# A change to a kernel

A Trainium2 kernel in raw Bass for eight cores. Each change is traced through the code before it is run; then its result is given, and at the end why.

## The inputs

From the reference program:

~~~python
kernel_name = 'mk_sandwich_d1_jaxref_1024_f1374e'
def setup_inputs(seed: int = 0):
    np.random.seed(seed)
    _w = jnp.asarray
    def _L0_attn_setup():
        import math
        import jax, jax.numpy as jnp
        import numpy as np
        D_MODEL = 1024
        N_HEADS = 16
        D_K = D_MODEL // N_HEADS
        EPS = 1e-06
        def _kernel_feats(data, P):
            norm = 1.0 / math.sqrt(math.sqrt(D_K))
            proj = jnp.einsum('bhnd,fd->bhnf', data * norm, P)
            return jax.nn.relu(proj) + 1e-06
        key = jax.random.key(seed)
        ks = jax.random.split(key, 10)
        B, N = (4, 8192)
        s = 1.0 / math.sqrt(D_MODEL)
        inp = {'x': jax.random.normal(ks[0], (B, N, D_MODEL), jnp.float32), 'Wq': jax.random.normal(ks[1], (D_MODEL, D_MODEL), jnp.float32) * s, 'bq': jnp.zeros((D_MODEL,), jnp.float32), 'Wk': jax.random.normal(ks[2], (D_MODEL, D_MODEL), jnp.float32) * s, 'bk': jnp.zeros((D_MODEL,), jnp.float32), 'Wv': jax.random.normal(ks[3], (D_MODEL, D_MODEL), jnp.float32) * s, 'bv': jnp.zeros((D_MODEL,), jnp.float32), 'Wo': jax.random.normal(ks[4], (D_MODEL, D_MODEL), jnp.float32) * s, 'bo': jnp.zeros((D_MODEL,), jnp.float32), 'P': jax.random.normal(ks[5], (D_K, D_K), jnp.float32)}
        return inp
    _L0_attn_in = _L0_attn_setup()
    def _L0_ffn_setup():
        import jax, jax.numpy as jnp
        import numpy as np
        MANT_BITS = 8
        _PWL_X = jnp.linspace(-4.0, 4.0, 33, dtype=jnp.float32)
        _PWL_Y = 0.5 * _PWL_X * (1.0 + jax.lax.erf(_PWL_X / jnp.sqrt(jnp.float32(2.0))))
        def float2fix(x, mantissa_bits):
            s = jnp.float32(2.0 ** mantissa_bits)
            q = jnp.round(x * s) / s
            return x + jax.lax.stop_gradient(q - x)
        def pwlin_gelu_basic(x, mantissa_bits_in, mantissa_bits_out):
            xq = float2fix(x, mantissa_bits_in)
            y = jnp.interp(xq, _PWL_X, _PWL_Y)
            y = jnp.where(xq > 4.0, xq, jnp.where(xq < -4.0, jnp.float32(0.0), y))
            return float2fix(y, mantissa_bits_out)
        key = jax.random.key(seed)
        k_x, k_w1, k_b1, k_w2, k_b2 = jax.random.split(key, 5)
        dim, ff_dim = (1024, 4096)
        B, S = (32, 512)
        sc1 = 1.0 / np.sqrt(dim)
        sc2 = 1.0 / np.sqrt(ff_dim)
        return {'x': jax.random.normal(k_x, (B, S, dim), dtype=jnp.float32), 'w1': jax.random.uniform(k_w1, (dim, ff_dim), jnp.float32, -sc1, sc1), 'b1': jax.random.uniform(k_b1, (ff_dim,), jnp.float32, -sc1, sc1), 'w2': jax.random.uniform(k_w2, (ff_dim, dim), jnp.float32, -sc2, sc2), 'b2': jax.random.uniform(k_b2, (dim,), jnp.float32, -sc2, sc2)}
    _L0_ffn_in = _L0_ffn_setup()
    _d = {
        "L0_attn_x": _L0_attn_in["x"],
        "L0_attn_Wq": _L0_attn_in["Wq"],
        "L0_attn_bq": _L0_attn_in["bq"],
        "L0_attn_Wk": _L0_attn_in["Wk"],
        "L0_attn_bk": _L0_attn_in["bk"],
        "L0_attn_Wv": _L0_attn_in["Wv"],
        "L0_attn_bv": _L0_attn_in["bv"],
        "L0_attn_Wo": _L0_attn_in["Wo"],
        "L0_attn_bo": _L0_attn_in["bo"],
        "L0_attn_P": _L0_attn_in["P"],
        "L0_ffn_w1": _L0_ffn_in["w1"],
        "L0_ffn_b1": _L0_ffn_in["b1"],
        "L0_ffn_w2": _L0_ffn_in["w2"],
        "L0_ffn_b2": _L0_ffn_in["b2"],
    }
    _x0 = _d["L0_attn_x"]
    _d["L0_attn_x"] = jax.random.normal(jax.random.fold_in(jax.random.key(seed), 1), (32, 2048, 1024), dtype=_x0.dtype)
    del _x0
    return _d
~~~

## The kernel

This version passes the check below. Parts that the changes do not touch are left out, as marked.

~~~python
import contextlib
import numpy as np
import ml_dtypes
import concourse.bass as bass
import concourse.mybir as mybir
from concourse.bass_utils import run_bass_kernel_spmd
F32 = mybir.dt.float32
BF16 = mybir.dt.bfloat16
I32 = mybir.dt.int32
AF = mybir.ActivationFunctionType
ALU = mybir.AluOpType
BFNP = ml_dtypes.bfloat16
B, N, D, H, DK, FF = 32, 2048, 1024, 16, 64, 4096
NCORES = 8
BCORE = B // NCORES
NT = BCORE * N // 128
NBLK = NT // 2
NQ = 8
LAG = 3
CNORM = float(DK ** -0.25)
EPS_LN = 1e-5
EPS_ATT = 1e-6
MAGIC = 49152.0
class Prog:
    ENGS = ("T", "V", "S", "G", "Y")
    def __init__(self, nc, es):
        self.nc, self.es = nc, es
        self.sem, self.count = {}, {}
        self.ops = {e: [] for e in self.ENGS}
        self.seen = {e: {} for e in self.ENGS}
        for e in ("T", "V", "S", "G"):
            self.semaphore(e)
    def semaphore(self, name):
        if name not in self.sem:
            self.sem[name] = self.es.enter_context(self.nc.semaphore("s_" + name))
            self.count[name] = 0
        return self.sem[name]
    def emit(self, eng, fn, waits, sig, step, own):
        sem = self.semaphore(sig) if sig else None
# ... lines 40 to 53 left out
        def run(h):
            for s, v in (todo[:-1] if own else todo):
                h.wait_ge(s, v)
            ins = fn(h)
            if own and todo:
                ins.wait_op(todo[-1][0], todo[-1][1], "sem-ge")
            if sem is not None:
                ins.then_inc(sem, step)
        self.ops[eng].append(run)
        return tok
    def V(self, fn, *waits, own=True):
        return self.emit("V", fn, waits, "V", 1, own)
    def S(self, fn, *waits, own=True):
        return self.emit("S", fn, waits, "S", 1, own)
    def G(self, fn, *waits):
        return self.emit("G", fn, waits, "G", 1, True)
    def T(self, fn, *waits, sig=False):
        return self.emit("T", fn, waits, "T" if sig else None, 1, False)
    def dma(self, eng, sig, out, in_, *waits):
        return self.emit(eng, lambda h: h.dma_start(out=out, in_=in_), waits, sig, 16, False)
    def done(self, eng, sig):
        n = self.count[sig]
        s = self.sem[sig]
        self.ops[eng].append(lambda h: h.wait_ge(s, n))
def build_program():
    nc = bass.Bass("TRN2", target_bir_lowering=False)
    def inp(name, shape, dt=F32):
        return nc.dram_tensor(name, shape, dt, kind="ExternalInput").ap()
# ... lines 82 to 87 left out
    w2_d = inp("w2_d", [FF, D])
    pbd_d = inp("pbd_d", [128, 128])
    bk_d = inp("bk_d", [128, 8])
    bq_d = inp("bq_d", [128, 8])
    bvb_d = inp("bvb_d", [128, D])
    b1_d = inp("b1_d", [128, 32])
    bo3_d = inp("bo3_d", [3, D])
    b23_d = inp("b23_d", [3, D])
    msk3_d = inp("msk3_d", [3, 2])
    sel_d = inp("sel_d", [48, D], BF16)
    idb_d = inp("idb_d", [128, 128], BF16)
    mskb_d = inp("mskb_d", [128, 128], BF16)
    msk16_d = inp("msk16_d", [128, 128], BF16)
    yout = nc.dram_tensor("yout", [BCORE, N, D], F32, kind="ExternalOutput").ap()
    qscr = nc.dram_tensor("qscr", [NBLK, 128, 8, 256], BF16).ap()
    mscr = nc.dram_tensor("mscr", [BCORE, 128, 8 * D], BF16).ap()
    w2scr = nc.dram_tensor("w2scr", [128, 32 * D], BF16).ap()
# ... lines 105 to 107 left out
    with es:
        p = Prog(nc, es)
        base = 16512
        KB = 1024
        def sb(name, kb, cols, dt):
            off = base + int(kb * KB)
            return nc.alloc_sbuf_tensor_at(name, [128, cols], dt, offset=off, align_bytes=32)[:]
# ... lines 115 to 138 left out
        mst = [sb(f"mst{i}", k, D, BF16) for i, k in enumerate((192.5, 194.5, 136, 138, 140, 142))]
        mskb = sb("mskb", 196.5, 128, BF16)
        msk16 = sb("msk16", 196.75, 128, BF16).rearrange("p (c j) -> p c j", j=16)
        pbf = sb("pbf", 197, 128, F32)
        pbb = sb("pbb", 197.5, 128, BF16)
        bqn = sb("bqn", 197.75, 8, F32)
        msk3 = sb("msk3", 197.875, 4, F32)
        bkn = sb("bkn", 198, 8, F32)
        bkx = sb("bkx", 184.25, D, F32)
        bo3 = sb("bo3", 188.5, D, F32)
        b23 = sb("b23", 192.5, D, F32)
        msb = sb("msb", 64, 8 * D, BF16)
        w2r = [sb(f"w2r{i}", k, 2 * D, BF16) for i, k in enumerate((80, 84, 88, 92, 190.5, 194.5))]
        y0b = [sb(f"y0b{i}", 96 + 4 * i, D, F32) for i in range(2)]
        y1b = [sb(f"y1b{i}", 104 + 4 * i, D, F32) for i in range(2)]
        rr = [sb(f"rr{i}", 112 + 4 * i, D, F32) for i in range(2)]
        kbuf = [sb(f"kbuf{i}", 120 + 4 * i, D, I32) for i in range(2)]
        jbi = [sb(f"jbi{i}", 148 + 4 * i, D, I32) for i in range(2)]
        jbf = [a.bitcast(F32) for a in jbi]
        segb = sb("segb", 172.25, D, I32)
        qf = [sb(f"qf{i}", k, 8 * 256, BF16).rearrange("p (c j) -> p c j", j=256)
              for i, k in enumerate((176.25, 164))]
# ... lines 161 to 164 left out
        hilo = sb("hilo", 147, 256, BF16)
        yb = [sb(f"yb{i}", k, D, BF16) for i, k in enumerate((184.25, 186.25, 188.5))]
        sel = sb("sel", 198.5, D, BF16)
        b2row = sb("b2row", 200.5, D, BF16)
        junk = sb("junk", 202.5, D, BF16)
        idb = sb("idb", 204.5, 128, BF16)
        one = sb("one", 204.75, 128, BF16)
# ... lines 172 to 174 left out
        rsA = sb("rsA", 206.5, NT, F32)
        st = sb("st", 206.75, 96, F32)
        b1s = sb("b1s", 207.125, 32, F32)
        chs = sb("chs", 207.25, 8, F32)
        cst = sb("cst", 207.3125, 8, F32)
        e3 = sb("e3", 207.375, 128, BF16)
        c_half, c_q, c_seg, c_mag = (cst[:, k:k + 1] for k in range(4))
        bk = [es.enter_context(nc.psum_tensor(f"bk{i}", [128, 512], F32)) for i in range(8)]
        bk = [b[:] for b in bk]
        psT = bk[4].bitcast(BF16)
        def chunks(ap, n=4):
            return ap.rearrange("p (c j) -> p c j", c=n)
        t_x = {}
        rows = lambda a: a.rearrange("(c p) d -> p c d", p=128)
        seg3 = lambda a, n: a.rearrange("p (c d) -> p c d", c=n)
        def load_w(name, k, dst, src, *w):
            return p.dma("Y", f"{name}{k}", seg3(dst, 8)[:, 2 * k:2 * k + 2, :],
                         rows(src)[:, 2 * k:2 * k + 2, :], *w)
        def cast_w(k, dst, src, t_src):
            a, b = (slice((2 * k + i) * D, (2 * k + i + 1) * D) for i in range(2))
            return [p.V(lambda v: v.tensor_copy(out=dst[:, a], in_=src[:, a]), t_src),
                    p.S(lambda s: s.copy(out=dst[:, b], in_=src[:, b]), t_src)]
        for out, src in ((pbf, pbd_d), (idb, idb_d), (bqn, bq_d), (bkn, bk_d)):
            t_c0 = p.dma("Y", "c0", out, src)
        t_x[0] = p.dma("Y", "x0", xr[0], xtile[0])
        t_wk = [load_w("lk", k, wkf, wk_n) for k in range(4)]
        t_x[1] = p.dma("Y", "x1", xr[1], xtile[1])
        t_wv = [load_w("lv", k, wvf, wv_t) for k in range(4)]
        for t in range(2, 4):
            t_x[t] = p.dma("Y", f"x{t}", xr[t], xtile[t])
        t_one = p.V(lambda v: v.memset(one, 1.0))
        t_z = p.V(lambda v: v.memset(e3, 0.0))
        t_z = p.V(lambda v: v.memset(e3[64:67], 1.0), t_z)
        t_z = p.V(lambda v: v.memset(b2row, 0.0))
        t_z = p.V(lambda v: v.memset(sel, 0.0))
        for col, val in ((c_half, -0.5), (c_q, 0.25), (c_seg, -31.5 / 64.0), (c_mag, MAGIC)):
            t_cst = p.V(lambda v, col=col, val=val: v.memset(col, val))
        for i in range(2):
# ... lines 213 to 219 left out
        def ln_stats(t):
            c = 12 * (t % 2)
            s6 = st[:, c:c + 12]
            a = p.V(lambda v: v.bn_stats(out=s6[:, 0:6], in_=xr[t % 4][:, 0:512]), t_x[t], t_mv.get(t - 2))
            b = p.V(lambda v: v.bn_stats(out=s6[:, 6:12], in_=xr[t % 4][:, 512:1024]))
            return b, s6
# ... lines 226 to 234 left out
        def ln_apply(t):
            t_xn[t] = p.V(lambda v: v.tensor_scalar(
                out=xn[t % 2], in0=xr[t % 4], scalar1=mv[:, 2 * t:2 * t + 1],
                scalar2=rsA[:, t:t + 1], op0=ALU.subtract, op1=ALU.mult),
                t_mv[t], t_rs[t], t_tp.get(t - 2))
        def load_x(t):
            t_x[t] = p.dma("Y", f"x{t % 4}", xr[t % 4], xtile[t], t_xn[t - 4])
        t_qmm = {}
        def ln_transpose(t, free):
            for c in range(8):
                tt = p.T(lambda e, c=c: e.transpose(psT[:, c * 128:c * 128 + 128],
                                                    in_=xn[t % 2][:, c * 128:c * 128 + 128],
                                                    identity=idb),
                         *((t_xn[t], free) if c == 0 else ()), sig=(c == 7))
            t_tp[t] = tt
        def ln_evac(t):
            q = (t % 4) * 128
            t_te[t] = p.V(lambda v: v.tensor_copy(out=xnT[(t // 4) % 2][:, :, q:q + 128],
                                                  in_=chunks(psT, 8)),
                          t_tp[t], t_qmm.get(t // 4 - 2))
        def ln_transpose_dma(t):
            q = (t % 4) * 128
            t_te[t] = p.emit("Y", lambda h: h.dma_start_transpose(
                out=xnT[(t // 4) % 2][:, :, q:q + 128], in_=xn[t % 2]),
                (t_xn[t], t_qmm.get(t // 4 - 2)), f"t{t % 2}", 16, False)
            t_tp[t] = t_te[t]
        t_fe = {}
        def fold(name, hf, src, dst, banks, t_src, ev):
            for d in range(8):
                n = hf * 8 + d
                i = banks[n % len(banks)]
                for c in range(4):
                    o = (hf * 4 + c) * D + d * 128
                    tt = p.T(lambda e, o=o, c=c, i=i: e.matmul(
                        bk[i][:, c * 128:c * 128 + 128], lhsT=src[:, o:o + 128], rhs=pbb,
                        start=(c == 0), stop=(c == 3)),
                        *((*t_src[4 * hf:4 * hf + 4], t_pbb, *t_free.get(i, ())) if c == 0 else ()),
                        sig=(c == 3))
                out = dst[:, d * D + hf * 512:d * D + hf * 512 + 512]
                if ev[n % len(ev)] == "S":
                    t_free[i] = [p.S(lambda s, out=out, i=i: s.copy(out=out, in_=bk[i]), tt)]
                else:
                    t_free[i] = [p.V(lambda v, out=out, i=i: v.tensor_copy(out=out, in_=bk[i]), tt)]
                t_fe[name] = [*t_fe.get(name, ())[-1:], *t_free[i]]
            return tt
# ... lines 280 to 288 left out
        for hf in range(2):
# ... lines 290 to 303 left out
        ln_apply(1)
        for t in range(4, 6):
            load_x(t)
        for out, src in ((msk3[64:67, 0:2], msk3_d), (bo3[64:67], bo3_d),
                         (b23[64:67], b23_d), (b1s, b1_d),
                         (mskb, mskb_d), (msk16, msk16_d.rearrange("p (c j) -> p c j", j=16))):
            t_c1 = p.dma("Y", "c1", out, src)
        t_sel = p.dma("Y", "c2", sel[0:48], sel_d, t_z)
        t_wq = [load_w("lq", k, wqf, wq_n, *t_wkc[2 * k:2 * k + 2]) for k in range(4)]
        def split3(src, out, t_row):
            a = src[64:67]
            h = junk[64:67]
            tt = None
            for k in range(2):
                tt = p.V(lambda v: v.tensor_copy(out=h, in_=a), tt, t_row)
                tt = p.V(lambda v, k=k: v.scalar_tensor_tensor(
                    out=a, in0=h, scalar=msk3[64:67, k:k + 1], in1=a, op0=ALU.mult, op1=ALU.add), tt)
            return p.V(lambda v: v.tensor_copy(out=out[64:67], in_=a), tt)
        def bias_rows():
            s1 = st[64:67, 90:91]
            b1 = p.V(lambda v: v.tensor_scalar(out=b1s, in0=b1s, scalar1=256.0, scalar2=None,
                                               op0=ALU.mult), t_c1)
            r = p.V(lambda v: v.reduce_sum(out=s1, in_=bo3[64:67], axis=mybir.AxisListType.X))
            r = p.V(lambda v: v.tensor_scalar(out=s1, in0=s1, scalar1=-1.0 / D, scalar2=None,
                                              op0=ALU.mult), r)
            r = p.V(lambda v: v.tensor_scalar(out=bo3[64:67], in0=bo3[64:67], scalar1=s1,
                                              scalar2=None, op0=ALU.add), r)
            r = split3(bo3, sel, r)
            return b1, split3(b23, b2row, r)
        t_ka, t_kf, t_ve, t_qe, t_kv, t_kve, t_qs = {}, {}, {}, {}, {}, {}, {}
        def k_proj(t):
            for hf in range(2):
                for d in range(8):
                    tt = p.T(lambda e, d=d, hf=hf: e.matmul(
                        bk[hf], lhsT=xnT[(t // 4) % 2][:, d, (t % 4) * 128:(t % 4) * 128 + 128],
                        rhs=wkp[:, d * D + hf * 512:d * D + hf * 512 + 512],
                        start=(d == 0), stop=(d == 7)),
                        *((t_te[t], *t_fe["k"], *t_free[hf]) if d == 0 else ()), sig=(d == 7))
                t_ka[(t, hf)] = p.V(lambda v, hf=hf: v.tensor_tensor(
                    out=kf[t % 2][:, hf * 512:hf * 512 + 512], in0=bk[hf],
                    in1=bkb[:, hf * 512:hf * 512 + 512], op=ALU.add),
                    tt, t_bkb, t_kv.get(t - 2))
                t_free[hf] = [t_ka[(t, hf)]]
        def k_floor(t):
            t_kf[t] = p.V(lambda v: v.tensor_scalar(out=kf[t % 2], in0=kf[t % 2], scalar1=EPS_ATT,
                                                    scalar2=None, op0=ALU.max), t_ka[(t, 1)])
# ... lines 350 to 372 left out
        def q_store(n):
            b, c = divmod(n, 8)
            t_qs[n] = p.dma("Y", f"q{n % 4}", qscr[2 * b:2 * b + 2, :, c, :].rearrange("b p j -> p b j"),
                            qst[n % 4].rearrange("p (b j) -> p b j", b=2), t_qe[n])
# ... lines 377 to 388 left out
        t_mk, t_ks, t_kt, t_ch, t_ms = {}, {}, {}, {}, {}
        def kv_out(s):
            t_kve[s] = []
            for i, n in enumerate((3, 3, 2)):
                t_kve[s].append(p.S(lambda e, i=i, n=n: e.copy(
                    out=kvs[:, 3 * i:3 * i + n, :],
                    in_=bk[5 + i][:, 0:129 * n].rearrange("p (c j) -> p c j", j=129)),
                    t_kv[16 * s + 15], t_mk.get(s - 1), t_row))
        def kv_mask(s):
            for c in range(8):
                tt = p.V(lambda v, c=c: v.scalar_tensor_tensor(
                    out=kvb[:, c, :], in0=bvb[:, c * 128:c * 128 + 128], scalar=kvs[:, c, 128:129],
                    in1=kvs[:, c, 0:128], op0=ALU.mult, op1=ALU.add),
                    *t_kve[s], t_kt.get(s - 1), t_c1, t_bvb)
            t_ks[s] = p.V(lambda v: v.tensor_tensor(
                out=ksz[s], in0=msk16, in1=kvs[:, :, 128:129].to_broadcast([128, 8, 16]),
                op=ALU.mult))
            t_mk[s] = p.V(lambda v: v.tensor_tensor(
                out=kvb, in0=kvb, in1=mskb.unsqueeze(1).to_broadcast([128, 8, 128]), op=ALU.mult), tt)
        def kv_transpose(s, free):
            for c in range(8):
                tt = p.T(lambda e, c=c: e.transpose(psT[:, c * 128:c * 128 + 128], in_=kvb[:, c, :],
                                                    identity=idb),
                         *((t_mk[s], free) if c == 0 else ()), sig=(c == 7))
            t_kt[s] = tt
            return p.V(lambda v: v.tensor_copy(out=kvT, in_=psT), tt, t_ms.get((s - 1, 7, "mm")))
        def k_const(s, free):
            for c in range(8):
                tt = p.T(lambda e, c=c: e.matmul(bk[4][0:16, 0:1], lhsT=ksz[s][:, c, :],
                                                 rhs=one[:, 0:1], start=(c == 0), stop=(c == 7)),
                         *((t_ks[s], free) if c == 0 else ()), sig=(c == 7))
            t_ch[s] = p.V(lambda v: v.tensor_scalar(
                out=chs[0:16, s:s + 1], in0=bk[4][0:16, 0:1], scalar1=EPS_ATT, scalar2=EPS_ATT,
                op0=ALU.mult, op1=ALU.add), tt)
            return t_ch[s]
# ... lines 424 to 451 left out
        FB = [bk[2], bk[3]]
        HB = [bk[6], bk[7]]
        ACC = [bk[0], bk[1], bk[4], bk[5]]
        f_free = [[], []]
        t_qf, t_x2l, t_m, t_hl, t_bc, t_qn, t_o = {}, {}, {}, {}, {}, {}, {}
        t_or, t_osq, t_x2, t_x2r, t_xa, t_xt, t_xe = {}, {}, {}, {}, {}, {}, {}
        t_w1mm, t_k, t_y0, t_y1, t_seg, t_j, t_d, t_p, t_z, t_y = ({} for _ in range(10))
        t_w2mm, t_w2l, t_acc, t_dr, t_fr, t_fi, t_add, t_st = ({} for _ in range(8))
        t_jk = {0: None}
        def load_q(J):
            w = t_o[(J - 2, 1)] if J >= 2 else (t_ka[(NT - 1, 1)], t_kv.get(NT - 1))[J]
            n = 8 * (J // 2)
            t_qf[J] = p.dma("Y", f"f{J % 2}", qf[J % 2], qscr[J], w, *(t_qs[n + c] for c in range(4, 8)))
        def load_x2(m, *t_w):
            w = t_add[m - 6] if m >= 6 else (t_xn[NT - 1] if m < 4 else t_qmm[15])
            t_x2l[m] = p.dma("Y", f"x{m % 6}", xr[m % 6], xtile[m], w, *t_w)
        def load_m(s, k):
            w = t_o[(8 * s - 1, 1)] if s else t_ka[(NT - 1, 1)]
            a = slice(2 * k * D, 2 * k * D + 2 * D)
            t_m.setdefault(s, []).append(p.dma("Y", f"msb{k}", msb[:, a], mscr[s][:, a], w,
                                               t_ms[(s, 2 * k, "st")], t_ms[(s, 2 * k + 1, "st")]))
        def load_w2(n, *w):
            o = (n % 16) * 2 * D
            t_w2l[n] = p.dma("Y", f"w{n % 6}", w2r[n % 6], w2scr[:, o:o + 2 * D], t_w2,
                             t_w2mm.get((n - 6) // 2), *w)
# ... lines 477 to 490 left out
        def fr_bc(J, k):
            f = (k + 1) % 2
            for i in range(2):
                c = 2 * k + i
                tt = p.T(lambda e, c=c, i=i: e.matmul(
                    FB[f][:, i * 256:i * 256 + 256], lhsT=sel[:, c * 128:c * 128 + 128],
                    rhs=hilo, start=(i == 0), stop=(i == 1)),
                    *((t_hl[J], t_sel, t_row, *f_free[f]) if i == 0 else ()), sig=(i == 1))
            t_bc[J] = tt
            t_bc[(J, k)] = tt
        def fr_qn(J, k):
            f = (k + 1) % 2
            a = qf[J % 2][:, 2 * k:2 * k + 2, :]
            t_qn[J] = p.V(lambda v: v.scalar_tensor_tensor(
                out=a, in0=a, scalar=EPS_ATT, in1=chunks(FB[f], 2), op0=ALU.add, op1=ALU.mult),
                t_bc[(J, k)])
            f_free[f] = [t_qn[J]]
        def fr_o(J, s2):
            for hf in range(2):
                b = FB[hf]
                p.T(lambda e, b=b, hf=hf: e.matmul(
                    b, lhsT=e3, rhs=sel[:, hf * 512:hf * 512 + 512],
                    start=True, stop=False), t_qn[J], *t_m[J // 8], t_row, t_sel, *f_free[hf])
                for c in range(8):
                    tt = p.T(lambda e, c=c, b=b, hf=hf: e.matmul(
                        b, lhsT=qf[J % 2][:, c, s2 * 128:s2 * 128 + 128],
                        rhs=msb[:, c * D + hf * 512:c * D + hf * 512 + 512],
                        start=False, stop=(c == 7)), sig=(c == 7))
                t_o[(J, s2, hf)] = tt
            t_o[(J, s2)] = tt
        def fr_sq(J, s2):
            o = 46 + 5 * s2
            col = lambda i: st[:, o + i:o + i + 1]
            for hf in range(2):
                a = p.S(lambda s, hf=hf: s.activation(out=junk[:, hf * 512:hf * 512 + 512], in_=FB[hf],
                                                      func=AF.Square, accum_out=col(hf)),
                        t_o[(J, s2, hf)], t_or.get((J - 1, s2)), t_jk[0], own=False)
            t_jk[0] = t_osq[(J, s2)] = a
            g = p.G(lambda g: g.tensor_tensor(out=col(2), in0=col(0), in1=col(1), op=ALU.add), a)
            g = p.G(lambda g: g.tensor_scalar(out=col(3), in0=col(2), scalar1=1.0 / D, scalar2=EPS_LN,
                                              op0=ALU.mult, op1=ALU.add), g)
            t_or[(J, s2)] = p.G(lambda g: g.tensor_tensor(out=col(4), in0=col(3), in1=c_half,
                                                          op=ALU.pow), g, t_x2.get((J - 1, s2)))
        def fr_x2(J, s2):
            m = 2 * J + s2
            r = st[:, 50 + 5 * s2:51 + 5 * s2]
            for hf in range(2):
                a = xr[m % 6][:, hf * 512:hf * 512 + 512]
                t = p.V(lambda v, a=a, hf=hf: v.scalar_tensor_tensor(
                    out=a, in0=FB[hf], scalar=r, in1=a, op0=ALU.mult, op1=ALU.add),
                    t_or[(J, s2)], t_x2l[m])
                f_free[hf] = [t]
            t_x2[(J, s2)] = t
# ... lines 544 to 558 left out
        def fr_xn(J, s2):
            m = 2 * J + s2
            mean, r = mv[:, 2 * m:2 * m + 1], st[:, 60 + 5 * s2:61 + 5 * s2]
            t_xa[(J, s2)] = p.V(lambda v: v.tensor_scalar(
                out=xn2, in0=xr[m % 6], scalar1=mean, scalar2=r, op0=ALU.subtract, op1=ALU.mult),
                t_x2r[(J, s2)], t_xt.get((J, 0) if s2 else (J - 1, 1)), t_tp[NT - 1])
        def fr_t(J, s2):
            b = FB[s2].bitcast(BF16)
            for c in range(8):
                tt = p.T(lambda e, c=c: e.transpose(b[:, c * 128:c * 128 + 128],
                                                    in_=xn2[:, c * 128:c * 128 + 128], identity=idb),
                         *((t_xa[(J, s2)], *f_free[s2]) if c == 0 else ()), sig=(c == 7))
            t_xt[(J, s2)] = tt
        def fr_te(J, s2):
            b = FB[s2].bitcast(BF16)
            t_xe[(J, s2)] = p.V(lambda v: v.tensor_copy(
                out=xnF[J % 2][:, :, s2 * 128:s2 * 128 + 128], in_=chunks(b, 8)),
                t_xt[(J, s2)], t_w1mm.get((8 * (J - 2) + 7, 1)), t_kv[NT - 1], t_mk[BCORE - 1])
            f_free[s2] = [t_xe[(J, s2)]]
        def fr_t_dma(J, s2):
            t_xt[(J, s2)] = t_xe[(J, s2)] = p.emit("Y", lambda h: h.dma_start_transpose(
                out=xnF[J % 2][:, :, s2 * 128:s2 * 128 + 128], in_=xn2),
                (t_xa[(J, s2)], t_w1mm.get((8 * (J - 2) + 7, 1)), t_kv[NT - 1], t_mk[BCORE - 1]),
                f"t{s2}", 16, False)
        def ff_w1(g, a):
            j, i = divmod(g, NQ)
            for sub in range(2):
                fc = 4 * i + 2 * a + sub
                for d in range(8):
                    tt = p.T(lambda e, d=d, fc=fc, sub=sub: e.matmul(
                        HB[a][:, sub * 256:sub * 256 + 256],
                        lhsT=w1[:, d * FF + fc * 128:d * FF + fc * 128 + 128], rhs=xnF[j % 2][:, d, :],
                        start=(sub == 0 and d == 0), stop=(sub == 1 and d == 7)),
                        *((t_xe[(j, 0)], t_xe[(j, 1)], t_w1, t_k.get((g - 1, a)), t_kve[BCORE - 1][2])
                          if sub == 0 and d == 0 else ()), sig=(sub == 1 and d == 7))
            t_w1mm[(g, a)] = tt
        def ff_k(g, a):
            i = g % NQ
            for sub in range(2):
                fc = 4 * i + 2 * a + sub
                o = a * 512 + sub * 256
                t_k[(g, a)] = p.S(lambda s, sub=sub, fc=fc, o=o: s.activation(
                    out=kbuf[g % 2][:, o:o + 256], in_=HB[a][:, sub * 256:sub * 256 + 256],
                    func=AF.Identity, scale=256.0, bias=b1s[:, fc:fc + 1]),
                    t_w1mm[(g, a)], t_j.get(g - 2), t_seg.get(g - 2), t_b1s, t_lastm)
        def ff_seg(g):
            t_seg[g] = p.S(lambda s: s.activation(out=segb, in_=kbuf[g % 2], func=AF.Identity,
                                                  scale=1.0 / 64.0, bias=c_seg),
                           t_k[(g, 1)], t_y1.get(g - 1), *t_lastq)
        def ff_y01(g):
            t_y0[g] = p.S(lambda s: s.activation(out=y0b[g % 2], in_=segb, func=AF.Gelu, scale=0.25),
                          t_seg[g], t_z.get(g - 2), t_qmm[15])
            t_y1[g] = p.S(lambda s: s.activation(out=y1b[g % 2], in_=segb, func=AF.Gelu, scale=0.25,
                                                 bias=c_q), t_p.get(g - 2))
        def ff_j(g):
            t_j[g] = p.V(lambda v: v.tensor_scalar(out=jbi[g % 2], in0=kbuf[g % 2], scalar1=63,
                                                   scalar2=None, op0=ALU.bitwise_and),
                         t_k[(g, 1)], t_y.get(g - 2), t_qmm[15])
        def ff_d(g):
            t_d[g] = p.V(lambda v: v.tensor_tensor(out=y1b[g % 2], in0=y1b[g % 2], in1=y0b[g % 2],
                                                   op=ALU.subtract), t_y1[g])
        def ff_p(g):
            t_p[g] = p.V(lambda v: v.tensor_tensor(out=jbf[g % 2], in0=jbi[g % 2], in1=y1b[g % 2],
                                                   op=ALU.mult), t_d[g], t_j[g])
        def ff_z(g):
            t_z[g] = p.V(lambda v: v.scalar_tensor_tensor(out=jbf[g % 2], in0=jbf[g % 2],
                                                          scalar=1.0 / 64.0, in1=y0b[g % 2],
                                                          op0=ALU.mult, op1=ALU.add), t_p[g])
        def ff_y(g):
            t_y[g] = p.V(lambda v: v.tensor_scalar(out=yb[g % 3], in0=jbf[g % 2], scalar1=MAGIC,
                                                   scalar2=MAGIC, op0=ALU.add, op1=ALU.subtract),
                         t_z[g], t_w2mm.get(g - 3), t_kt[BCORE - 1])
        def ff_w2(q):
            j, i = divmod(q, NQ)
            for n in range(4):
                s2, hf = divmod(n, 2)
                if i == 0:
                    p.T(lambda e, n=n, hf=hf: e.matmul(
                        ACC[n], lhsT=e3, rhs=b2row[:, hf * 512:hf * 512 + 512],
                        start=True, stop=False), t_dr.get((j - 1, n)), *t_acc0)
                for f in range(4):
                    pr = 2 * q + f // 2
                    tt = p.T(lambda e, f=f, pr=pr, n=n, s2=s2, hf=hf: e.matmul(
                        ACC[n], lhsT=yb[q % 3][:, f * 256 + s2 * 128:f * 256 + s2 * 128 + 128],
                        rhs=w2r[pr % 6][:, (f % 2) * D + hf * 512:(f % 2) * D + hf * 512 + 512],
                        start=False, stop=(i == 7 and f == 3)),
                        t_y[q], t_w2l[pr], sig=(f == 3 and (n == 3 or i == 7)))
                t_acc[(q, n)] = tt
            t_w2mm[q] = tt
        def fi_drain(j, n):
            s2, hf = divmod(n, 2)
            o = 28 + 9 * s2
            t_dr[(j, n)] = p.V(lambda v: v.scalar_tensor_tensor(
                out=rr[s2][:, hf * 512:hf * 512 + 512], in0=ACC[n], scalar=MAGIC,
                in1=c_mag.to_broadcast([128, 512]), op0=ALU.add, op1=ALU.subtract,
                accum_out=st[:, o + hf:o + hf + 1]),
                t_acc[(8 * j + 7, n)], t_st.get((j - 1, s2)), t_fr.get((j - 1, s2)), own=False)
# ... lines 656 to 672 left out
        def fi_norm(j, s2):
            o = 28 + 9 * s2
            t_fi[(j, s2)] = p.S(lambda s: s.activation(
                out=rr[s2], in_=rr[s2], func=AF.Identity, scale=st[:, o + 7:o + 8],
                bias=st[:, o + 8:o + 9]), t_fr[(j, s2)])
        def fi_add(j, s2):
            m = 2 * j + s2
            t_add[m] = p.V(lambda v: v.tensor_tensor(out=rr[s2], in0=rr[s2], in1=xr[m % 6], op=ALU.add),
                           t_fi[(j, s2)])
        def fi_store(j, s2):
            m = 2 * j + s2
            t_st[(j, s2)] = p.dma("Y", f"o{s2}", ytile[m], rr[s2], t_add[m])
        t_wof = {}
        for t in range(NT):
# ... lines 687 to 709 left out
                k_proj(t)
                k_floor(t)
            if t == NT - 1:
                load_q(0)
                for k in range(4):
                    load_m(0, k)
            v_proj(t)
            if t == 3:
                t_wqc = [x for k in range(4) for x in cast_w(k, stq, wqf, t_wq[k])]
                for hf in range(2):
                    t_fq = fold("q", hf, stq, wqp, (0, 1, 2, 3), t_wqc, "VS")
            if t == 6:
                t_b1s, t_row = bias_rows()
            if t == 3:
                t_bvb = p.dma("Y", "c4", bvb, bvb_d)
            if 4 <= t < 8:
                t_wof[t - 4] = load_w("wo", t - 4, stwo, wo_t, *t_wvc)
# ... lines 727 to 768 left out
        def last_q(c):
            q_proj(NT // 4 - 1, c)
            q_store(n + c)
# ... lines 772 to 787 left out
            fr_bc(0, k)
            fr_qn(0, k)
        last_q(5)
        fr_o(0, 0)
        fr_sq(0, 0)
        kv_mask(s)
        last_q(6)
        fr_x2(0, 0)
        fr_sq2(0, 0)
        last_q(7)
        t_kte[s] = kv_transpose(s, t_ch[s - 1])
        k_const(s, t_kte[s])
        fr_o(0, 1)
        fr_sq(0, 1)
        fr_x2(0, 1)
        fr_sq2(0, 1)
        fr_xn(0, 0)
# ... lines 805 to 814 left out
        fr_te(0, 1)
        t_mend = [t_ms[(s, c, "st")] for c in range(2, 8)]
        t_lastm = t_ms[(s, 7, "mm")]
        t_lastq = [t_qs[8 * 16 - 4 + i] for i in range(4)]
        t_acc0 = [*t_free[0], *t_free[1], *t_free[4], *t_free[5]]
        for n in range(4, 6):
            load_w2(n, t_lastm, *t_mend, t_mk[s], t_qe[127])
        load_q(1)
        load_x2(2, *t_mend)
        load_x2(3, *t_mend)
        for g in range(NBLK * NQ + LAG):
            j, i = divmod(g, NQ)
            J = j + 1
            front = J < NBLK
            last = j - 1 if j >= 1 else None
            if front and i == 7 and J + 1 < NBLK:
                load_x2(2 * J + 2)
                load_x2(2 * J + 3)
            if g < NBLK * NQ:
                ff_w1(g, 0)
                ff_w1(g, 1)
            if 1 <= g <= NBLK * NQ:
                ff_y01(g - 1)
            if g < NBLK * NQ:
                ff_k(g, 0)
            if last is not None and i == 3:
                fi_stat(last, 0)
            if last is not None and i == 4:
                fi_stat(last, 1)
            if front and i == 5:
                fr_sq(J, 1)
            if last is not None and i == 5:
                fi_norm(last, 1)
            if g < NBLK * NQ:
                ff_k(g, 1)
                ff_seg(g)
            if front and i == 1:
                fr_bc(J, 0)
                fr_bc(J, 1)
            if front and i == 3:
                fr_o(J, 0)
            if 1 <= g <= NBLK * NQ:
                ff_d(g - 1)
            if 2 <= g <= NBLK * NQ + 1:
                ff_y(g - 2)
            if 1 <= g <= NBLK * NQ:
                ff_p(g - 1)
            if front and i == 1:
                fr_qn(J, 0)
                fr_qn(J, 1)
            if front and i == 4:
                fr_x2(J, 0)
            if front and i == 5:
                fr_xn(J, 0)
                fr_t_dma(J, 0)
                fr_x2(J, 1)
            if front and i == 6:
                fr_xn(J, 1)
# ... lines 873 to 876 left out
            if last is not None and i == 6:
                fi_add(last, 1)
                fi_store(last, 1)
            if 1 <= g <= NBLK * NQ:
                ff_z(g - 1)
            if g < NBLK * NQ:
                ff_j(g)
            if front and i == 0:
                fr_den(J)
            if i >= 5 and (J + 1) % 8 == 0 and J + 1 < NBLK:
                load_m((J + 1) // 8, i - 5)
            if i == 0 and J % 8 == 0 and J < NBLK:
# ... lines 889 to 913 left out
        for s2 in range(2):
# ... lines 915 to 922 left out
        def _(h):
            for f in p.ops["T"]:
                f(h)
        @block.vector
        def _(h):
            for f in p.ops["V"]:
                f(h)
        @block.scalar
        def _(h):
            for f in p.ops["S"]:
                f(h)
        @block.gpsimd
        def _(h):
            for f in p.ops["G"]:
                f(h)
        @block.sync
        def _(h):
            for f in p.ops["Y"]:
                f(h)
    return nc
def _host_inputs(inputs):
    f32 = np.float32
    asc = np.ascontiguousarray
    get = lambda n: np.asarray(inputs[n], f32)
    P_ = get("L0_attn_P")
# ... lines 948 to 950 left out
    sel = np.zeros((48, D), f32)
# ... lines 952 to 954 left out
    mskb = np.zeros((128, 128), f32)
    mskb[0:64, 0:64] = 1.0
    mskb[64:128, 64:128] = 1.0
    msk16 = np.zeros((128, 8, 16), f32)
# ... lines 959 to 962 left out
    common = {
# ... lines 964 to 968 left out
        "bq_d": col(get("L0_attn_bq"), 8),
        "bvb_d": asc(np.broadcast_to(get("L0_attn_bv").reshape(1, D), (128, D))),
        "b1_d": col(get("L0_ffn_b1"), 32),
        "bo3_d": asc(np.broadcast_to(get("L0_attn_bo").reshape(1, D), (3, D))),
        "b23_d": asc(np.broadcast_to(get("L0_ffn_b2").reshape(1, D), (3, D))),
        "msk3_d": np.array([[0, 0], [-1, 0], [-1, -1]], f32),
        "sel_d": sel.astype(BFNP),
        "idb_d": np.eye(128, dtype=f32).astype(BFNP),
        "mskb_d": mskb.astype(BFNP),
        "msk16_d": msk16.reshape(128, 128).astype(BFNP),
    }
    x = asc(get("L0_attn_x"))
    return [dict(common, xin=x[i * BCORE:(i + 1) * BCORE]) for i in range(NCORES)]
def kernel(**inputs):
    in_maps = _host_inputs(inputs)
    nc = build_program()
    res = run_bass_kernel_spmd(nc, in_maps, core_ids=list(range(NCORES)))
    return np.concatenate([np.asarray(r["yout"]) for r in res.results], axis=0)
~~~

## The check

Each version is built for the chip and then run in the instruction-level simulator with its race detector on. The run must end, and the outputs must be finite and agree with the reference within bounds. A version can fail by a data race, a semaphore race, a deadlock, NaN or inf, wrong values, a read of memory that it has not written, or a refusal by the build. The simulator fills memory that was never written with NaN and refuses most reads of bytes that still belong to an earlier tile. The race detector takes semaphore waits and drains, with what follows from them, as order. Queue order serves between TensorE's matmuls and transposes, except in the row-tile case below; on another engine it does not order a compute instruction's write after an earlier compute instruction's read, whatever the distance. It also counts as data races, when nothing orders them, two engines on one PSUM bank and 32-partition quadrant, reads included; two matmuls from different row tiles of one tiling mode into one bank and quadrant; and two Pool instructions in which different Q7 cores both read or both write the same 16 partitions, the cores being counted from each operand's start partition. A wait on an engine's compute instruction covers its earlier compute instructions. Most reads of SBUF or PSUM bytes last written under another tensor's name are refused, padding included.

## Change 1, to the kernel above

~~~diff
--- before.py
+++ after.py
@@ -91,9 +91,8 @@
     bq_d = inp("bq_d", [128, 8])
     bvb_d = inp("bvb_d", [128, D])
     b1_d = inp("b1_d", [128, 32])
-    bo3_d = inp("bo3_d", [3, D])
-    b23_d = inp("b23_d", [3, D])
-    msk3_d = inp("msk3_d", [3, 2])
+    bo_d = inp("bo_d", [1, D])
+    b2_d = inp("b2_d", [1, D])
     sel_d = inp("sel_d", [48, D], BF16)
     idb_d = inp("idb_d", [128, 128], BF16)
     mskb_d = inp("mskb_d", [128, 128], BF16)
@@ -142,19 +141,16 @@
         pbf = sb("pbf", 197, 128, F32)
         pbb = sb("pbb", 197.5, 128, BF16)
         bqn = sb("bqn", 197.75, 8, F32)
-        msk3 = sb("msk3", 197.875, 4, F32)
         bkn = sb("bkn", 198, 8, F32)
         bkx = sb("bkx", 184.25, D, F32)
-        bo3 = sb("bo3", 188.5, D, F32)
-        b23 = sb("b23", 192.5, D, F32)
         msb = sb("msb", 64, 8 * D, BF16)
         w2r = [sb(f"w2r{i}", k, 2 * D, BF16) for i, k in enumerate((80, 84, 88, 92, 190.5, 194.5))]
         y0b = [sb(f"y0b{i}", 96 + 4 * i, D, F32) for i in range(2)]
-        y1b = [sb(f"y1b{i}", 104 + 4 * i, D, F32) for i in range(2)]
+        y1b = sb("y1b", 104, D, F32)
         rr = [sb(f"rr{i}", 112 + 4 * i, D, F32) for i in range(2)]
         kbuf = [sb(f"kbuf{i}", 120 + 4 * i, D, I32) for i in range(2)]
-        jbi = [sb(f"jbi{i}", 148 + 4 * i, D, I32) for i in range(2)]
-        jbf = [a.bitcast(F32) for a in jbi]
+        jbi = sb("jbi", 148, D, I32)
+        jbf = jbi.bitcast(F32)
         segb = sb("segb", 172.25, D, I32)
         qf = [sb(f"qf{i}", k, 8 * 256, BF16).rearrange("p (c j) -> p c j", j=256)
               for i, k in enumerate((176.25, 164))]
@@ -165,7 +161,8 @@
         hilo = sb("hilo", 147, 256, BF16)
         yb = [sb(f"yb{i}", k, D, BF16) for i, k in enumerate((184.25, 186.25, 188.5))]
         sel = sb("sel", 198.5, D, BF16)
-        b2row = sb("b2row", 200.5, D, BF16)
+        bot = sb("bot", 152, D, F32)
+        b2t = sb("b2t", 108, D, F32)
         junk = sb("junk", 202.5, D, BF16)
         idb = sb("idb", 204.5, 128, BF16)
         one = sb("one", 204.75, 128, BF16)
@@ -177,7 +174,6 @@
         b1s = sb("b1s", 207.125, 32, F32)
         chs = sb("chs", 207.25, 8, F32)
         cst = sb("cst", 207.3125, 8, F32)
-        e3 = sb("e3", 207.375, 128, BF16)
         c_half, c_q, c_seg, c_mag = (cst[:, k:k + 1] for k in range(4))
         bk = [es.enter_context(nc.psum_tensor(f"bk{i}", [128, 512], F32)) for i in range(8)]
         bk = [b[:] for b in bk]
@@ -203,9 +199,6 @@
         for t in range(2, 4):
             t_x[t] = p.dma("Y", f"x{t}", xr[t], xtile[t])
         t_one = p.V(lambda v: v.memset(one, 1.0))
-        t_z = p.V(lambda v: v.memset(e3, 0.0))
-        t_z = p.V(lambda v: v.memset(e3[64:67], 1.0), t_z)
-        t_z = p.V(lambda v: v.memset(b2row, 0.0))
         t_z = p.V(lambda v: v.memset(sel, 0.0))
         for col, val in ((c_half, -0.5), (c_q, 0.25), (c_seg, -31.5 / 64.0), (c_mag, MAGIC)):
             t_cst = p.V(lambda v, col=col, val=val: v.memset(col, val))
@@ -304,32 +297,17 @@
         ln_apply(1)
         for t in range(4, 6):
             load_x(t)
-        for out, src in ((msk3[64:67, 0:2], msk3_d), (bo3[64:67], bo3_d),
-                         (b23[64:67], b23_d), (b1s, b1_d),
-                         (mskb, mskb_d), (msk16, msk16_d.rearrange("p (c j) -> p c j", j=16))):
+        for out, src in ((b1s, b1_d), (mskb, mskb_d), (msk16, msk16_d.rearrange("p (c j) -> p c j", j=16))):
             t_c1 = p.dma("Y", "c1", out, src)
         t_sel = p.dma("Y", "c2", sel[0:48], sel_d, t_z)
         t_wq = [load_w("lq", k, wqf, wq_n, *t_wkc[2 * k:2 * k + 2]) for k in range(4)]
-        def split3(src, out, t_row):
-            a = src[64:67]
-            h = junk[64:67]
-            tt = None
-            for k in range(2):
-                tt = p.V(lambda v: v.tensor_copy(out=h, in_=a), tt, t_row)
-                tt = p.V(lambda v, k=k: v.scalar_tensor_tensor(
-                    out=a, in0=h, scalar=msk3[64:67, k:k + 1], in1=a, op0=ALU.mult, op1=ALU.add), tt)
-            return p.V(lambda v: v.tensor_copy(out=out[64:67], in_=a), tt)
-        def bias_rows():
-            s1 = st[64:67, 90:91]
-            b1 = p.V(lambda v: v.tensor_scalar(out=b1s, in0=b1s, scalar1=256.0, scalar2=None,
-                                               op0=ALU.mult), t_c1)
-            r = p.V(lambda v: v.reduce_sum(out=s1, in_=bo3[64:67], axis=mybir.AxisListType.X))
-            r = p.V(lambda v: v.tensor_scalar(out=s1, in0=s1, scalar1=-1.0 / D, scalar2=None,
+        def centre_bo(t_in):
+            m = st[:, 90:91]
+            r = p.V(lambda v: v.reduce_sum(out=m, in_=bot, axis=mybir.AxisListType.X), t_in)
+            r = p.V(lambda v: v.tensor_scalar(out=m, in0=m, scalar1=-1.0 / D, scalar2=None,
                                               op0=ALU.mult), r)
-            r = p.V(lambda v: v.tensor_scalar(out=bo3[64:67], in0=bo3[64:67], scalar1=s1,
-                                              scalar2=None, op0=ALU.add), r)
-            r = split3(bo3, sel, r)
-            return b1, split3(b23, b2row, r)
+            return p.V(lambda v: v.tensor_scalar(out=bot, in0=bot, scalar1=m, scalar2=None,
+                                                 op0=ALU.add), r)
         t_ka, t_kf, t_ve, t_qe, t_kv, t_kve, t_qs = {}, {}, {}, {}, {}, {}, {}
         def k_proj(t):
             for hf in range(2):
@@ -393,7 +371,7 @@
                 t_kve[s].append(p.S(lambda e, i=i, n=n: e.copy(
                     out=kvs[:, 3 * i:3 * i + n, :],
                     in_=bk[5 + i][:, 0:129 * n].rearrange("p (c j) -> p c j", j=129)),
-                    t_kv[16 * s + 15], t_mk.get(s - 1), t_row))
+                    t_kv[16 * s + 15], t_mk.get(s - 1), t_bkb))
         def kv_mask(s):
             for c in range(8):
                 tt = p.V(lambda v, c=c: v.scalar_tensor_tensor(
@@ -456,7 +434,7 @@
         t_qf, t_x2l, t_m, t_hl, t_bc, t_qn, t_o = {}, {}, {}, {}, {}, {}, {}
         t_or, t_osq, t_x2, t_x2r, t_xa, t_xt, t_xe = {}, {}, {}, {}, {}, {}, {}
         t_w1mm, t_k, t_y0, t_y1, t_seg, t_j, t_d, t_p, t_z, t_y = ({} for _ in range(10))
-        t_w2mm, t_w2l, t_acc, t_dr, t_fr, t_fi, t_add, t_st = ({} for _ in range(8))
+        t_w2mm, t_w2l, t_acc, t_dr, t_fr, t_fi, t_add, t_st, t_sd = ({} for _ in range(9))
         t_jk = {0: None}
         def load_q(J):
             w = t_o[(J - 2, 1)] if J >= 2 else (t_ka[(NT - 1, 1)], t_kv.get(NT - 1))[J]
@@ -495,7 +473,7 @@
                 tt = p.T(lambda e, c=c, i=i: e.matmul(
                     FB[f][:, i * 256:i * 256 + 256], lhsT=sel[:, c * 128:c * 128 + 128],
                     rhs=hilo, start=(i == 0), stop=(i == 1)),
-                    *((t_hl[J], t_sel, t_row, *f_free[f]) if i == 0 else ()), sig=(i == 1))
+                    *((t_hl[J], t_sel, *f_free[f]) if i == 0 else ()), sig=(i == 1))
             t_bc[J] = tt
             t_bc[(J, k)] = tt
         def fr_qn(J, k):
@@ -505,17 +483,23 @@
                 out=a, in0=a, scalar=EPS_ATT, in1=chunks(FB[f], 2), op0=ALU.add, op1=ALU.mult),
                 t_bc[(J, k)])
             f_free[f] = [t_qn[J]]
+        def o_seed(J, s2):
+            for hf in range(2):
+                f_free[hf] = [p.S(lambda s, hf=hf: s.copy(out=FB[hf], in_=bot[:, hf * 512:hf * 512 + 512]),
+                                  t_bo, *f_free[hf], own=False)]
+        def acc_seed(j, n):
+            hf = n % 2
+            t_sd[(j, n)] = p.S(lambda s: s.copy(out=ACC[n], in_=b2t[:, hf * 512:hf * 512 + 512]),
+                               t_b2, t_dr.get((j - 1, n)), *t_acc0, own=False)
         def fr_o(J, s2):
             for hf in range(2):
                 b = FB[hf]
-                p.T(lambda e, b=b, hf=hf: e.matmul(
-                    b, lhsT=e3, rhs=sel[:, hf * 512:hf * 512 + 512],
-                    start=True, stop=False), t_qn[J], *t_m[J // 8], t_row, t_sel, *f_free[hf])
                 for c in range(8):
                     tt = p.T(lambda e, c=c, b=b, hf=hf: e.matmul(
                         b, lhsT=qf[J % 2][:, c, s2 * 128:s2 * 128 + 128],
                         rhs=msb[:, c * D + hf * 512:c * D + hf * 512 + 512],
-                        start=False, stop=(c == 7)), sig=(c == 7))
+                        start=False, stop=(c == 7), skip_group_check=True),
+                        *((t_qn[J], *t_m[J // 8], *f_free[hf]) if c == 0 else ()), sig=(c == 7))
                 t_o[(J, s2, hf)] = tt
             t_o[(J, s2)] = tt
         def fr_sq(J, s2):
@@ -608,41 +592,37 @@
         def ff_y01(g):
             t_y0[g] = p.S(lambda s: s.activation(out=y0b[g % 2], in_=segb, func=AF.Gelu, scale=0.25),
                           t_seg[g], t_z.get(g - 2), t_qmm[15])
-            t_y1[g] = p.S(lambda s: s.activation(out=y1b[g % 2], in_=segb, func=AF.Gelu, scale=0.25,
-                                                 bias=c_q), t_p.get(g - 2))
+            t_y1[g] = p.S(lambda s: s.activation(out=y1b, in_=segb, func=AF.Gelu, scale=0.25,
+                                                 bias=c_q), t_p.get(g - 1))
         def ff_j(g):
-            t_j[g] = p.V(lambda v: v.tensor_scalar(out=jbi[g % 2], in0=kbuf[g % 2], scalar1=63,
+            t_j[g] = p.V(lambda v: v.tensor_scalar(out=jbi, in0=kbuf[g % 2], scalar1=63,
                                                    scalar2=None, op0=ALU.bitwise_and),
-                         t_k[(g, 1)], t_y.get(g - 2), t_qmm[15])
+                         t_k[(g, 1)], t_y.get(g - 1), t_qmm[15])
         def ff_d(g):
-            t_d[g] = p.V(lambda v: v.tensor_tensor(out=y1b[g % 2], in0=y1b[g % 2], in1=y0b[g % 2],
+            t_d[g] = p.V(lambda v: v.tensor_tensor(out=y1b, in0=y1b, in1=y0b[g % 2],
                                                    op=ALU.subtract), t_y1[g])
         def ff_p(g):
-            t_p[g] = p.V(lambda v: v.tensor_tensor(out=jbf[g % 2], in0=jbi[g % 2], in1=y1b[g % 2],
+            t_p[g] = p.V(lambda v: v.tensor_tensor(out=jbf, in0=jbi, in1=y1b,
                                                    op=ALU.mult), t_d[g], t_j[g])
         def ff_z(g):
-            t_z[g] = p.V(lambda v: v.scalar_tensor_tensor(out=jbf[g % 2], in0=jbf[g % 2],
+            t_z[g] = p.V(lambda v: v.scalar_tensor_tensor(out=jbf, in0=jbf,
                                                           scalar=1.0 / 64.0, in1=y0b[g % 2],
                                                           op0=ALU.mult, op1=ALU.add), t_p[g])
         def ff_y(g):
-            t_y[g] = p.V(lambda v: v.tensor_scalar(out=yb[g % 3], in0=jbf[g % 2], scalar1=MAGIC,
+            t_y[g] = p.V(lambda v: v.tensor_scalar(out=yb[g % 3], in0=jbf, scalar1=MAGIC,
                                                    scalar2=MAGIC, op0=ALU.add, op1=ALU.subtract),
                          t_z[g], t_w2mm.get(g - 3), t_kt[BCORE - 1])
         def ff_w2(q):
             j, i = divmod(q, NQ)
             for n in range(4):
                 s2, hf = divmod(n, 2)
-                if i == 0:
-                    p.T(lambda e, n=n, hf=hf: e.matmul(
-                        ACC[n], lhsT=e3, rhs=b2row[:, hf * 512:hf * 512 + 512],
-                        start=True, stop=False), t_dr.get((j - 1, n)), *t_acc0)
                 for f in range(4):
                     pr = 2 * q + f // 2
                     tt = p.T(lambda e, f=f, pr=pr, n=n, s2=s2, hf=hf: e.matmul(
                         ACC[n], lhsT=yb[q % 3][:, f * 256 + s2 * 128:f * 256 + s2 * 128 + 128],
                         rhs=w2r[pr % 6][:, (f % 2) * D + hf * 512:(f % 2) * D + hf * 512 + 512],
-                        start=False, stop=(i == 7 and f == 3)),
-                        t_y[q], t_w2l[pr], sig=(f == 3 and (n == 3 or i == 7)))
+                        start=False, stop=(i == 7 and f == 3), skip_group_check=True),
+                        t_y[q], t_w2l[pr], t_sd[(j, n)], sig=(f == 3 and (n == 3 or i == 7)))
                 t_acc[(q, n)] = tt
             t_w2mm[q] = tt
         def fi_drain(j, n):
@@ -710,6 +690,7 @@
                 k_proj(t)
                 k_floor(t)
             if t == NT - 1:
+                t_bo = centre_bo(p.dma("Y", "c4", bot, bo_d.to_broadcast([128, D]), t_qmm[14]))
                 load_q(0)
                 for k in range(4):
                     load_m(0, k)
@@ -719,7 +700,8 @@
                 for hf in range(2):
                     t_fq = fold("q", hf, stq, wqp, (0, 1, 2, 3), t_wqc, "VS")
             if t == 6:
-                t_b1s, t_row = bias_rows()
+                t_b1s = p.V(lambda v: v.tensor_scalar(out=b1s, in0=b1s, scalar1=256.0, scalar2=None,
+                                                      op0=ALU.mult), t_c1)
             if t == 3:
                 t_bvb = p.dma("Y", "c4", bvb, bvb_d)
             if 4 <= t < 8:
@@ -788,6 +770,7 @@
             fr_bc(0, k)
             fr_qn(0, k)
         last_q(5)
+        o_seed(0, 0)
         fr_o(0, 0)
         fr_sq(0, 0)
         kv_mask(s)
@@ -797,6 +780,7 @@
         last_q(7)
         t_kte[s] = kv_transpose(s, t_ch[s - 1])
         k_const(s, t_kte[s])
+        o_seed(0, 1)
         fr_o(0, 1)
         fr_sq(0, 1)
         fr_x2(0, 1)
@@ -817,6 +801,9 @@
         t_lastm = t_ms[(s, 7, "mm")]
         t_lastq = [t_qs[8 * 16 - 4 + i] for i in range(4)]
         t_acc0 = [*t_free[0], *t_free[1], *t_free[4], *t_free[5]]
+        t_b2 = p.dma("Y", "c3", b2t, b2_d.to_broadcast([128, D]), t_qmm[15])
+        for n in range(4):
+            acc_seed(0, n)
         for n in range(4, 6):
             load_w2(n, t_lastm, *t_mend, t_mk[s], t_qe[127])
         load_q(1)
@@ -830,11 +817,16 @@
             if front and i == 7 and J + 1 < NBLK:
                 load_x2(2 * J + 2)
                 load_x2(2 * J + 3)
+            if front and i == 4:
+                fr_x2(J, 0)
             if g < NBLK * NQ:
                 ff_w1(g, 0)
                 ff_w1(g, 1)
             if 1 <= g <= NBLK * NQ:
                 ff_y01(g - 1)
+            if i == 3 and 1 <= j < NBLK:
+                for n in range(4):
+                    acc_seed(j, n)
             if g < NBLK * NQ:
                 ff_k(g, 0)
             if last is not None and i == 3:
@@ -847,7 +839,12 @@
                 fi_norm(last, 1)
             if g < NBLK * NQ:
                 ff_k(g, 1)
+            if front and i == 4:
+                o_seed(J, 1)
+            if g < NBLK * NQ:
                 ff_seg(g)
+            if front and i == 2:
+                o_seed(J, 0)
             if front and i == 1:
                 fr_bc(J, 0)
                 fr_bc(J, 1)
@@ -855,15 +852,11 @@
                 fr_o(J, 0)
             if 1 <= g <= NBLK * NQ:
                 ff_d(g - 1)
-            if 2 <= g <= NBLK * NQ + 1:
-                ff_y(g - 2)
             if 1 <= g <= NBLK * NQ:
                 ff_p(g - 1)
             if front and i == 1:
                 fr_qn(J, 0)
                 fr_qn(J, 1)
-            if front and i == 4:
-                fr_x2(J, 0)
             if front and i == 5:
                 fr_xn(J, 0)
                 fr_t_dma(J, 0)
@@ -879,6 +872,7 @@
                 fi_store(last, 1)
             if 1 <= g <= NBLK * NQ:
                 ff_z(g - 1)
+                ff_y(g - 1)
             if g < NBLK * NQ:
                 ff_j(g)
             if front and i == 0:
@@ -969,9 +963,8 @@
         "bq_d": col(get("L0_attn_bq"), 8),
         "bvb_d": asc(np.broadcast_to(get("L0_attn_bv").reshape(1, D), (128, D))),
         "b1_d": col(get("L0_ffn_b1"), 32),
-        "bo3_d": asc(np.broadcast_to(get("L0_attn_bo").reshape(1, D), (3, D))),
-        "b23_d": asc(np.broadcast_to(get("L0_ffn_b2").reshape(1, D), (3, D))),
-        "msk3_d": np.array([[0, 0], [-1, 0], [-1, -1]], f32),
+        "bo_d": asc(get("L0_attn_bo").reshape(1, D)),
+        "b2_d": asc(get("L0_ffn_b2").reshape(1, D)),
         "sel_d": sel.astype(BFNP),
         "idb_d": np.eye(128, dtype=f32).astype(BFNP),
         "mskb_d": mskb.astype(BFNP),
~~~

### Trace

1. Hunks in order.
- Inputs: `bo3_d`, `b23_d`, `msk3_d` become `bo_d`, `b2_d`, each [1, D]; the host dict matches.
- SBUF: `msk3`, `bo3`, `b23`, `b2row`, `e3` go. `y1b` and `jbi` become single (104 and 148 KB). `bot` takes 152, `b2t` takes 108.
- Three memsets go; `c1` carries three DMAs.
- `split3`/`bias_rows` become `centre_bo` on `st[:, 90:91]` and `bot`.
- `kv_out` waits `t_bkb` for `t_row`; `fr_bc` loses `t_row`.
- `o_seed` (banks 2, 3) and `acc_seed` (banks 0, 1, 4, 5) are ScalarE copies; `fr_o` and `ff_w2` lose their start=True matmul.
- FFN chain on single buffers; `ff_y(g - 1)` replaces `ff_y(g - 2)`.
- `bot` loads at t = 63 on `c4`; `b2t` loads on `c3` after the prologue. `t_b1s` is set directly.
- Loop: `fr_x2(J, 0)` moves to the top of i == 4; seeds sit at i == 2, 3, 4.

2. Space. 108 + 4 = 112, where `rr0` starts; 152 + 4 = 156, where `jbi[1]` ended. No growth.

3. Who held 152? Every `xnT` write waits `t_qmm.get(t // 4 - 2)`, so that token covers an `xnT` buffer's readers. `load_x2` for m = 4, 5 and the old `jbi` waited `t_qmm[15]`. `bot` waits `t_qmm[14]`, which suffices if 148 to 156 is `xnT[0]` (groups 0, 2, ..., 14). The `xnT` addresses are left out; the waits fit that layout. Since `bot` is filled by DMA before `centre_bo`, its reads see its own name.

4. Who held 108? `y0b` waited `t_qmm[15]` and `y1b` followed it on ScalarE; 96 to 112 behaves like the 16 KB of `wqp`. `b2t` waits `t_qmm[15]`, set once `last_q(7)` has been emitted. It is read only in `acc_seed`, behind `t_b2`.

5. Semaphores. `c4` served `bvb` (16) and now `bot` (32). Can bot's increments meet the wait for 16? `kv_mask(0)` on VectorE waits 16 far earlier; the `bot` DMA waits a matmul of group 14, whose inputs follow later VectorE work. Ordered by that chain. `c3` has no other printed use; whether hidden lines use it is not visible. `c1` ends at 48, all three DMAs, and `t_c1` holds that count.

6. `t_row` removals. `fr_bc` needs `sel`: the memset signals `t_z`, the `c2` DMA waits it, TensorE waits `t_sel`. Rows 48 to 127 stay zero. The old `kv_out` wait covered the bias rows' scratch, now gone; `bkx` is covered by `t_bkb`. `ff_k` still has `t_b1s`.

7. FFN run by hand. g = 0: `ff_j(0)` writes `jbi`. g = 1: `ff_y01(0)`, then VectorE d, p, z, y of 0, then `ff_j(1)` waiting `t_y[0]`. g = 2: `y1b` for 1 waits `t_p[0]`, the last reader, emitted at g = 1. At g = 20, `ff_y(19)` uses yb slot 1 and waits `t_w2mm[16]`, emitted at g = 19 with LAG 3. The last, `ff_y(255)`, comes at g = 256; `ff_w2(255)` belongs to g = 258. `ff_j` stops at 255. No trip reads a missing or overwritten value.

8. PSUM seeds: the has_written question. The Trainium skill's PSUM page says ScalarE writes do not set the bits, and a matmul without first_mm overwrites where the bit is clear. So every seeded column needs its bit set beforehand. In banks 2 and 3, `fr_bc` starts at i == 0 (clears the bank, sets columns 0 to 255), and i == 1 sets 256 to 511. All 512 bits are set before `o_seed(J, 0)`; `fr_o(J, 0)` leaves them set for the second seed. The bf16 transposes of `fr_t(0, s2)` clear bits, but the next block's `fr_bc` sets them again before its seed.

9. Same question for banks 0, 1, 4, 5 at j = 0. Banks 0 and 1 end with full 512-column projections (`k_proj`) or similar. Bank 4 held `kv_transpose`, bf16, which clears bits and sets none, then `k_const`, which sets one column in quadrant 0. If nothing full-width follows, `ACC[2]`'s seed would be lost in block 0, and b2 is not zero. Bank 5 likewise held only 387 columns. But `t_acc0` includes `t_free[4]` and `t_free[5]`, while `kv_transpose` and `k_const` take their own `free` argument. That points to `m_chunk`, which must run after the last `kv_transpose`, writing those banks with matmuls. `m_chunk` is left out, so this is not settled. For j ≥ 1 the previous block's matmuls left all bits set and nothing else touches ACC.

10. Bank conflicts. `o_seed` waits `f_free[hf]`, the last VectorE reader, then sets `f_free` to itself; `fr_o` waits it at c == 0 for each hf. `acc_seed(j, n)` waits `t_dr.get((j - 1, n))`: is that drain emitted by g = 8j + 3? `ff_w2(8j - 1)` falls at g = 8j + 2, and `fi_stat(last, 0)` at i == 3 needs drains 0 and 1, with only `ff_k` printed in between. Drains 2 and 3 must precede `ff_w2(8j)` at the end of that trip, which the old code also waited on; their place is hidden. `ff_w2` waits `t_sd[(j, n)]`.

11. `o_seed(J, 0)` at i == 2 must follow the last `fr_bc`/`fr_qn` pair, k = 2, 3. Those calls are in unprinted lines after i == 1's middle; the end of i == 1 fits. Not decidable further.

12. Deadlock. At i == 4 ScalarE's `o_seed(J, 1)` waits VectorE's `fr_x2(J, 0)`, now first on VectorE in that trip; it needs `t_or`, from `fr_sq(J, 0)`, which must be emitted at the end of i == 3, since no earlier line of i == 4 holds it. Every edge points to earlier emission. At i == 3 the seed waits a drain behind `ff_w2(8j - 1)`, which needs `ff_y(8j - 1)` from g = 8j: earlier too.

13. Legality. ScalarE fp32 SBUF to PSUM is allowed; a DMA source may repeat by broadcast, with 128 rows outermost. `skip_group_check=True` addresses the group check for seeded groups.

14. Weighing. No printed line shows a certain fault. The riskiest access is the first seed into banks 4 and 5, whose bits rest on hidden `m_chunk` writes; failure there would be wrong values. Next come the hidden drain and bc positions, which would be a race or wrong values. The single-buffer FFN chain is closed by `t_p.get(g - 1)` and `t_y.get(g - 1)`. The forecast is a pass, with moderate doubt.

Verdict before the run: it passes the check (chance of passing: 66 in 100).

### Result

The version passed the check.

## Why change 1 passed

A near version failed with a data race:

~~~text
PsumBankConflict: PSUM bank conflict (core 0): Activation WRITE(bk2) and the earlier PE WRITE(bk2) both use PSUM bank 2, partitions 0-31, and nothing orders them: the earlier instruction is PE instruction #4204 and engine Activation is only synchronized with PE instructions through #4185.
Prior Instruction I-4846 :  PE Matmult out=[dt.float32@bk2_set:[[512, 128], [1, 512]]] in=[dt.bfloat16@msb_90_set+2048:[[8192, 128], [1, 512]], dt.bfloat16@qf1_107_set+640:[[2048, 128], [1, 128]]] start_tensor_calc=False stop_tensor_calc=False tile_size=(128, 128) tile_position=(0, 0) 
[cut]
~~~

From that version to this one:

~~~diff
--- before.py
+++ after.py
@@ -818,4 +818,6 @@
                 load_x2(2 * J + 2)
                 load_x2(2 * J + 3)
+            if front and i == 4:
+                fr_x2(J, 0)
             if g < NBLK * NQ:
                 ff_w1(g, 0)
@@ -849,6 +851,4 @@
             if front and i == 3:
                 fr_o(J, 0)
-            if front and i == 4:
-                fr_x2(J, 0)
             if 1 <= g <= NBLK * NQ:
                 ff_d(g - 1)
~~~

The fragile place is the seed of banks 2 and 3 at i == 4. `o_seed(J, 1)` waits on whatever tokens `f_free[hf]` holds when it is emitted, then stores its own token there; `fr_o` waits on the same list. This rule is in the code: emission order decides which wait each instruction gets. Here `fr_x2(J, 0)` opens the trip. It puts the VectorE read, which follows `fr_o(J, 0)`, into `f_free`; the seed waits on that, and the next `fr_o` waits on the seed.

In the near version `fr_x2(J, 0)` is emitted after `o_seed(J, 1)`. Besides `t_bo`, the seed then waits only on the token left by `o_seed(J, 0)`, and `fr_x2` overwrites the seed's token, so `fr_o(J, 1)` no longer waits on the seed.

The message names the PE side. I-4846 reads `msb` at 2048 and `qf1` at 640, which gives c = 2, hf = 0, s2 = 1 and an odd J: a matmul of `fr_o(J, 1)` into bk2. The Activation writer is not named, but the only printed ScalarE writes to `bk2` are the seeds, and of these `o_seed(J, 1)` is the one left unordered against that matmul. That two engines on one bank and quadrant need an order is the message's rule, and the Trainium skill's PSUM page agrees.

The trace in hindsight. The forecast was right. Step 10 decided it, with its chain from `f_free` through the seed to `fr_o`; step 12 noticed that `fr_x2(J, 0)` is "now first on VectorE in that trip" but used that only against deadlock. That the seed's wait depends on this placement was not drawn out. Steps 3, 4, 5, 7, 9, 10, 11 and 12, among others, leaned on left-out lines. The result settles, for this check, the doubts over the bits of banks 4 and 5, the hidden drains and the place of the last `fr_bc`. Behaviour of the seeded banks on a chip: not run.

To carry over. When waits are taken from a mutable token list such as `f_free`, check the emission order of every reader and writer of the bank: an access added before the last reader's token is stored gets a stale wait, and its own token can then be overwritten.
